# A change to a kernel

A Trainium2 kernel in raw Bass. Each change is traced through the code before it is run; then its result is given, and at the end why.

## The inputs

From the reference program:

~~~python
kernel_name = 'mk_prb_d1_jaxref_r4_5739b7'
~~~

The reference program's inputs, by name, type and shape:

~~~text
L0_attn_x: float32 [2, 4096, 256]
L0_attn_W_qkv: float32 [256, 768]
L0_attn_b_qkv: float32 [768]
L0_ffn_W_exp: float32 [256, 1024]
L0_ffn_b_exp: float32 [1024]
L0_ffn_up_weights: float32 [10, 512, 2, 2]
L0_ffn_up_bias: float32 [1024]
L0_ffn_down_weights: float32 [10, 512, 2, 2]
L0_ffn_W_con: float32 [1024, 256]
L0_ffn_b_con: float32 [256]
L0_ffn_down_bias: float32 [256]
~~~

## The kernel

This version passes the check below. Parts that the changes do not touch are left out, as marked.

~~~python
from contextlib import ExitStack
from itertools import accumulate
import concourse.bass as bass
from concourse import mybir
F32 = mybir.dt.float32
BF16 = mybir.dt.bfloat16
F32R = mybir.dt.float32r
ALU = mybir.AluOpType
ACT = mybir.ActivationFunctionType
AX_X = mybir.AxisListType.X
P = 128
BANK = 512
EPS = 1e-5
HEADS = 16
class Chain:
    def __init__(self, engine, sem, done=0):
        self.engine, self.sem, self.done = engine, sem, done
    def __call__(self, instruction):
        self.done = self.done + 1
        instruction.then_inc(self.sem, 1)
        self.engine.wait_ge(self.sem, self.done)
def attention_and_butterfly_ffn(nc, x, w_qkv, b_qk_columns, b_v, w_exp, b_exp, up_planes, up_bias_columns, down_planes,
                                w_con_t, b_con, down_bias, out):
    B, N, D = x.shape
    HD = D // HEADS
    KD = D // P
    TILES = B * N // P
    CT = BANK // P
    CHUNKS = TILES // CT
    HID = w_exp.shape[1]
    HT = HID // P
    STAGES = up_planes.shape[0]
    PAIRS = HID // 2
    QB = 2048
    SUPER = B * N * HEADS // QB
    QG = QB // BANK
    QT = QB // P
    KT = N // P
    PARTS = 2
    ROWS = 3 * HD
    VW = 32
    MAX_PARTS = 2
    HALF_N = N // 2
    HALF_P = P // 2
    UNITS = KT // 2
    EXPS = QG * KT
    PIECES = N // BANK
    TILES_ALL = SUPER * QT
    UNITS_ALL = SUPER * UNITS
    TURN_TILE = 1
    AHEAD = QT + 3
# ... lines 52 to 60 stand in the diff
    diff_dram = nc.dram_tensor("k_difference_parts", [PARTS, B * D, BANK], F32, kind="Internal").ap()
    v_dram = nc.dram_tensor("v_columns", [CHUNKS, P, CT, D], F32, kind="Internal").ap()
    xnt_dram = nc.dram_tensor("xn_transposed", [P, KD, B * N], F32, kind="Internal").ap()
    x_tiles = x.rearrange("b (t p) d -> p (b t) d", p=P)
    out_tiles = out.rearrange("b (t p) d -> p (b t) d", p=P)
    with ExitStack() as ctx:
        before_ffn = ctx.enter_context(ExitStack())
        def sb(name, shape, dt=F32, until=ctx):
            return until.enter_context(nc.sbuf_tensor(name, shape, dt))
        def sem(name):
            return ctx.enter_context(nc.semaphore(name))
        psum = ctx.enter_context(nc.psum_tensor("psum", [P, 8, BANK], F32))
        y = sb("y", [P, TILES, D])
# ... lines 74 to 79 left out
        q_rows = [sb(f"q_rows{n}", [P, QB], F32R) for n in range(3)]
        k_rows = [sb("k_rows0", [P, HALF_N], F32R)]
        bias_up = sb("bias_up", [P, 2, HT])
        k_diff = [sb("k_diff0", [P, BANK], F32R, until=before_ffn)]
# ... lines 84 to 86 left out
        k_minus = sb("k_minus", [P, 2, BANK], F32R, until=prepare)
        wqkv_high = sb("wqkv_high", [P, KD, 3 * D], F32R, until=prepare)
        wqkv_low = sb("wqkv_low", [P, KD, 3 * D], F32R, until=prepare)
        xt_high = sb("xt_high", [P, 2 * KD, BANK], F32R, until=prepare)
        xt_low = sb("xt_low", [P, 2 * KD, BANK], F32R, until=prepare)
        nbias = sb("nbias", [P, 2, CT], until=prepare)
        bqk = sb("bqk", [P, 2 * KD], until=prepare)
        bv = sb("bv", [P, D], until=prepare)
        btail = sb("btail", [P, 2, D], until=prepare)
        stats = sb("stats", [P, 2 * CT, 6], until=prepare)
        mv = sb("mv", [P, 2 * CT, 2], until=prepare)
        std = sb("std", [P, 2, CT], until=prepare)
        rstd = sb("rstd", [P, 2, CT], until=prepare)
        eps = sb("eps", [P, 1], until=prepare)
        wait_slot = sb("wait_slot", [P, 1], until=prepare)
        xn = sb("xn", [P, 2 * CT, D], until=prepare)
        xnt = sb("xnt", [P, 2 * KD, BANK], until=prepare)
        v_sb = sb("v_sb", [P, 2, CT, D], until=prepare)
        wqkv = v_sb[:, :, :, :].rearrange("p a t d -> p (a t d)")[:, 0:KD * 3 * D].rearrange("p (k n) -> p k n", k=KD)
        parts = sb("parts", [P, 2 * KD * PARTS, BANK], F32R, until=prepare)
        k_kept = sb("k_kept", [P, KD, BANK], until=prepare)
        diff_parts = sb("diff_parts", [P, KD * PARTS, BANK], F32R, until=prepare)
# ... lines 109 to 111 left out
        def load_q(sp, head, half, slot, halves=(0, 1)):
            rows = bass.ds(HD * head, HD)
            for lower in (HALF_P * n for n in halves):
                for first, part in enumerate((0, 0, 1)):
                    src = q_dram[part, rows, QB * half:QB * half + QB]
                    dst = q_rows[slot][lower + HD * first:lower + HD * first + HD, :].bitcast(F32)
                    sp.dma_start(dst, src).then_inc(s_q[slot], 16)
        def load_k(sp, head, slot, halves=(0, 1), difference=True):
            rows = bass.ds(HD * head, HD)
            for half in halves:
                for first, part in enumerate((0, 1, 0)):
                    src = k_dram[part, rows, HALF_N * half:HALF_N * half + HALF_N]
                    lower = HALF_P * half + HD * first
                    sp.dma_start(k_rows[slot][lower:lower + HD, :].bitcast(F32), src).then_inc(s_k[slot], 16)
            for first, part in enumerate((0, 1, 0)) if difference else ():
                lower = HALF_P + HD * first
                sp.dma_start(k_diff[slot][lower:lower + HD, :].bitcast(F32), diff_dram[part, rows, :]).then_inc(s_k[slot], 16)
        ps_xt, ps_qk, ps_v = psum[:, 0:2, :], psum[:, 2:6, :], psum[:, 6:8, :]
# ... lines 130 to 158 left out
        def from_chunk(m):
            return ps_qk[:, m, :].rearrange("p (k t) -> p k t", t=QT) if m < KD else ps_qk[:, m, :]
        def in_chunk_order(m, dst):
            return dst.rearrange("p (t k) -> p k t", t=QT) if m < KD else dst
        def chunk_loop(step):
            for c in range(CHUNKS):
                step(c, c // 2, c % 2, min(c, 2), CHUNKS - c)
        IN_ROW = CHUNKS // B
        DIFF_FROM, DIFF_TO = IN_ROW - 2, IN_ROW - 1
        with nc.Block() as block:
            @block.gpsimd
            def _(pool):
# ... lines 171 to 180 left out
                nc.gpsimd.tensor_tensor(btail[:, 0, :], btail[:, 0, :], btail[:, 1, :], ALU.add).then_inc(s_res, 1)
                pool.wait_ge(s_res, 1)
                tail_bias = btail[:, 0, :].unsqueeze(1).to_broadcast([P, CT, D])
                with pool.Fori(0, CHUNKS) as c:
                    pool.wait_ge(s_xn, CT * c + CT)
                    tiles = y[:, bass.ds(CT * c, CT), :]
                    nc.gpsimd.tensor_tensor(tiles, tiles, tail_bias, ALU.add).then_inc(s_res, 1)
            @block.sync
            def _(sp):
# ... lines 190 to 199 left out
                def step(c, i, p, before, left):
# ... lines 201 to 206 left out
                    sp.dma_start(xnt_dram[:, :, bass.ds(BANK * c, BANK)], xnt[:, KD * p:KD * p + KD, :]).then_inc(s_xt_out[p], 16)
                    for m in range(2 * KD):
                        sp.wait_ge(s_parts, 2 * KD * c + m + 1)
                        rows = bass.ds(D * b + P * (m % KD), P)
                        dst = (q_dram if m < KD else k_dram)[:, rows, bass.ds(BANK * of_row, BANK)]
                        sp.dma_start(dst.rearrange("n r k -> r n k"), parts[:, PARTS * m:PARTS * m + PARTS, :].bitcast(F32))\
                          .then_inc(s_parts_out[m], 16)
                    if of_row == DIFF_TO:
                        for k in range(KD):
                            sp.wait_ge(s_diff_low, KD * b + k + 1)
                            rows = bass.ds(D * b + P * k, P)
                            sp.dma_start(diff_dram[:, rows, :].rearrange("n r k -> r n k"),
# ... lines 219 to 229 left out
                chunk_loop(step)
            @block.scalar
            def _(act):
# ... lines 233 to 261 left out
                def step(c, i, p, before, left):
# ... lines 263 to 273 left out
                    if left == 1:
                        act.wait_ge(s_k[0], 16 * K_LOADS)
                        for lower in (0, HALF_P):
                            keys = k_rows[0][lower:lower + ROWS, :].rearrange("p (c two k) -> p c two k", two=2, k=BANK)
                            nc.scalar.activation(k_minus[lower:lower + ROWS, :, :], keys[:, :, 1, :], ACT.Copy, scale=-1.0)\
# ... lines 279 to 286 left out
                chunk_loop(step)
            @block.vector
            def _(dve):
# ... lines 290 to 301 left out
                def scale_mean(c, p):
# ... lines 303 to 305 left out
                    nc.vector.reciprocal(rstd[:, p, :], std[:, p, :]).then_inc(s_rstd, 1)
                    dve.wait_ge(s_rstd, c + 1)
                    nc.vector.scalar_tensor_tensor(nbias[:, p, :], mv[:, CT * p:CT * p + CT, 0], -1.0, rstd[:, p, :],
                                                   ALU.mult, ALU.mult).then_inc(s_nbias, 1)
# ... lines 310 to 325 left out
                bv_pair = bv[:, :].unsqueeze(1).to_broadcast([P, 2, D])
                def low_part(c, m):
                    dve.wait_ge(s_high, 2 * KD * c + m + 1)
                    high = in_chunk_order(m, parts[:, PARTS * m, :].bitcast(F32))
                    nc.vector.scalar_tensor_tensor(in_chunk_order(m, parts[:, PARTS * m + 1, :]), from_chunk(m),
                                                   bqk[:, m:m + 1], high, ALU.add, ALU.subtract).then_inc(s_parts, 1)
                def step(c, i, p, before, left):
# ... lines 333 to 360 left out
                    for t in range(2):
                        dve.wait_ge(s_v_ps, 2 * c + t + 1)
                        nc.vector.tensor_tensor(v_sb[:, p, 2 * t:2 * t + 2, :], ps_v[:, t, :].rearrange("p (t d) -> p t d", t=2),
                                                bv_pair, ALU.add)\
                          .then_inc(s_v, 1)
                chunk_loop(step)
            @block.tensor
            def _(pe):
                def transposes(c, p, first=False):
# ... lines 370 to 373 left out
                    for k in range(KD):
                        for t in range(CT):
                            last = nc.tensor.transpose(ps_xt[:, k, P * t:P * t + P],
                                                       xn[:, CT * p + t, P * k:P * k + P], ident[:, :])
                    last.then_inc(s_xt_ps, 1)
# ... lines 379 to 381 left out
                def step(c, i, p, before, left):
# ... lines 383 to 387 left out
                    for m in range(2 * KD):
                        if m == KD and left > 1:
                            transposes(c + 1, 1 - p)
                        for n, (w, x, k) in enumerate(passes):
                            last = nc.tensor.matmul(ps_qk[:, m, :], w[:, k, P * m:P * m + P], x[:, KD * p + k, :],
                                                    start=(n == 0), stop=(n == len(passes) - 1))
                        last.then_inc(s_qk_ps, 1)
                    if before:
                        pe.wait_ge(s_v, 2 * c)
                    for t in range(CT):
                        for n, (w, x, k) in enumerate(passes):
                            last = nc.tensor.matmul(ps_v[:, t // 2, (t % 2) * D:(t % 2) * D + D],
                                                    x[:, KD * p + k, P * t:P * t + P],
                                                    w[:, k, 2 * D:3 * D], start=(n == 0), stop=(n == len(passes) - 1))
                        if t % 2:
                            last.then_inc(s_v_ps, 1)
                chunk_loop(step)
        prepare.close()
        probs = sb("probs", [P, 4, QG * BANK], until=before_ffn)
        maxima = sb("maxima", [P, 2, QT * COLUMNS], until=before_ffn)
        v_cols = sb("v_cols", [P, 2 * KT, VW], until=before_ffn)
# ... lines 409 to 422 stand in the diff
        hidden_high = sb("hidden_high", [P, HT, BANK], F32R)
        hidden_low = sb("hidden_low", [P, HT, BANK], F32R)
        up_to_planes = sb("up_to_planes", [P, BEFORE_PLANES])
# ... lines 426 to 437 stand in the diff
            n = len(by_vector)
# ... lines 439 to 445 stand in the diff
        for n in range(PAIRED):
            for i in range(0, PAIRS_OF_TILE, 2):
                for what in ("apart", "second"):
                    for pair in (i, i + 1):
                        use((n, what, pair), what == "second")
        use((PAIRED, DIFFERENCE), False)
        for n in range(PAIRED, TILES_ALL + TURN_TILE + 1):
            if n % QT == TURN_TILE:
                use(("neg", n // QT - 1), True)
            for j in range(PIECES if n < TILES_ALL else 0):
                if j != DIFFERENCE:
                    use((n, j), True)
                elif n + 1 < TILES_ALL:
                    use((n + 1, j), False)
        vector_uses, scalar_uses = list(accumulate(by_vector)), list(accumulate(by_scalar))
        def region(n):
            return psum[:, bank_of[n], :]
        def spilled(n):
            return PAIRS_OF_TILE * PAIRED + n - PAIRED + 1
# ... lines 465 to 468 left out
        s_set = sem("constants_set")
        s_region = sem("region_multiplied")
        s_region_free = sem("region_reduced")
        s_diff_ps = sem("difference_multiplied")
        s_spilled = sem("difference_rectified")
        s_fin = sem("maxima_finished")
# ... lines 475 to 482 stand in the diff
        s_wld = sem("ffn_weights_loaded")
        s_fold = sem("pool_chain")
        FIN = 3
        s_bup = sem("up_bias_loaded")
        s_wt_ps = sem("w_down_transposed")
        s_wt_high = sem("w_down_high_parts")
# ... lines 489 to 494 left out
        w_down_high, w_down_low = (rows[:, :].rearrange("p (m d) -> p m d", m=HT) for rows in (q_rows[2], k_rows[0]))
        ps_h = psum[:, 0:4, :]
        ps_d = psum[:, 4:8, :]
# ... lines 498 to 506 left out
        s_out = sem("out_stored")
        def ffn_loop(engine, step):
            for p in range(2):
                step(p, 0, p, p == 0)
            with engine.Fori(1, CHUNKS // 2) as i:
                for p in range(2):
# ... lines 513 to 519 stand in the diff
            for p in range(2):
                engine.wait_ge(s_v_out[p], 16 * CHUNKS // 2)
                engine.wait_ge(s_xt_out[p], 16 * CHUNKS // 2)
        with nc.Block() as block:
            @block.gpsimd
            def _(pool):
                wait_for_stores(pool)
                nc.gpsimd.memset(probs[0:MAX_PARTS, 2, :], 1.0).then_inc(s_ones, 1)
                ones = Chain(pool, s_set)
                ones(nc.gpsimd.memset(v_cols[:, :, HD:HD + 1], 1.0))
                ones(nc.gpsimd.memset(v_cols[:, :, HD + 1:VW], 0.0))
                chain = Chain(pool, s_fold)
                chain(nc.gpsimd.memset(w_up[:, 2, :], 0.0))
# ... lines 533 to 535 left out
                turns = [(w_up, 3, up_planes, s) for s in range(STAGES)]
                turns += [(w_down_t, KD, down_planes, s) for s in reversed(range(STAGES))]
                rows_of_turns = [(n, r) for n, turn in enumerate(turns) for r in range(turn[1])]
                mult, add = ALU.mult, ALU.add
                def load_planes(n):
                    _, _, src, s = turns[n]
# ... lines 542 to 548 stand in the diff
                    a, b = pair[:, r, :, 0, :], pair[:, r, :, 1, :]
                    def plane(to, of):
                        index = 2 * of + to if down else 2 * to + of
# ... lines 552 to 558 stand in the diff
                            if n == 0:
                                pool.wait_ge(s_wld, 48)
# ... lines 561 to 588 stand in the diff
                def load_v(n, slot):
                    b, head = divmod(n, HEADS)
                    for c in range(IN_ROW):
                        src = v_dram[IN_ROW * b + c, :, :, HD * head:HD * head + HD]
                        at = KT * slot + CT * c
                        sp.dma_start(v_cols[:, at:at + CT, 0:HD], src).then_inc(s_vc[slot], 16)
                def place_neg(m):
                    sp.wait_ge(s_region_free, vector_uses[use_of["neg", m]])
                    for lower in (0, HALF_P):
                        dst = q_rows[m % 4][lower + ROWS:lower + ROWS + MAX_PARTS, :].bitcast(F32)
# ... lines 599 to 602 left out
                for slot in range(2):
                    for lower in (0, HALF_P):
                        dst = k_rows[slot][lower + ROWS:lower + ROWS + MAX_PARTS, :].bitcast(F32)
                        sp.dma_start(dst, probs[0:MAX_PARTS, 2, :]).then_inc(s_ones_in, 16)
# ... lines 607 to 609 left out
                for s in range(SUPER):
                    head, more = s // 2 + 1, s + 2 < SUPER
                    if s > 0:
                        sp.wait_ge(s_exp, EXPS * s)
                    if more:
                        load_q(sp, head, s % 2, (s + 2) % 4)
# ... lines 616 to 622 stand in the diff
                sp.dma_start(bias_up[:, 0, :], up_bias_columns).then_inc(s_bup, 16)
                sp.wait_ge(s_neg_in, 2 * 16 * SUPER)
                sp.wait_ge(s_ones_in, 16 * 4)
                for n in range(4):
                    sp.wait_ge(s_q[n], 16 * LOADS * SUPER // 4)
                for n in range(2):
                    sp.wait_ge(s_k[n], 16 * K_LOADS * SUPER // 4)
                    sp.wait_ge(s_vc[n], 16 * IN_ROW * SUPER // 4)
                def load(c, p):
                    sp.dma_start(xnt2[:, KD * p:KD * p + KD, :], xnt_dram[:, :, bass.ds(BANK * c, BANK)]).then_inc(s_xnt2[p], 16)
# ... lines 633 to 635 left out
                def step(c, p, more=True):
# ... lines 637 to 642 left out
                with sp.Fori(0, CHUNKS // 2 - 1) as i:
                    for p in range(2):
                        step(2 * i + p, p)
                for p in range(2):
                    step(CHUNKS - 2 + p, p, more=False)
                sp.wait_ge(s_out, 16 * CHUNKS)
                for p in range(2):
                    sp.wait_ge(s_xnt2[p], 16 * CHUNKS // 2)
            @block.scalar
            def _(act):
# ... lines 653 to 662 stand in the diff
                    if nth >= QG:
                        act.wait_ge(s_region_free, vector_uses[use_of[(nth - QG) // PAIRS_OF_TILE, "second",
                                                                      (nth - QG) % PAIRS_OF_TILE]])
                    nc.scalar.activation(probs[:, 1, BANK * (nth % QG):BANK * (nth % QG) + BANK],
                                         region(use_of[n, "apart", i]), ACT.Relu).then_inc(s_spilled, 1)
                def rectify(n):
                    act.wait_ge(s_diff_ps, spilled(n))
                    if n >= PAIRED + 2:
                        act.wait_ge(s_region_free, vector_uses[use_of[n - 2, MERGED]])
                    nc.scalar.activation(spill[:, n % 2, :], region(use_of[n, DIFFERENCE]), ACT.Relu).then_inc(s_spilled, 1)
                for n in range(PAIRED):
                    for i in range(PAIRS_OF_TILE):
                        rectify_pair(n, i)
                for n in range(PAIRED, AHEAD):
                    rectify(n)
                act.wait_ge(s_ones_in, 16 * 4)
                act.wait_ge(s_region_free, vector_uses[use_of[PAIRED - 1, "second", PAIRS_OF_TILE - 1]])
                for r in range(QG):
                    exp(0, r)
                rectify(AHEAD)
                for r in range(QG, 2 * QG):
                    exp(0, r)
                for u in range(UNITS_ALL):
                    if u + 1 < UNITS_ALL:
                        for r in range(QG):
                            exp(u + 1, r)
                    if u + AHEAD + 1 < TILES_ALL:
                        rectify(u + AHEAD + 1)
                    if u + 1 < UNITS_ALL:
                        for r in range(QG, 2 * QG):
# ... lines 693 to 699 stand in the diff
                        if not first or m >= 2:
                            act.wait_ge(s_h_low, HT * c + m - 1)
                        nc.scalar.activation(gelus[:, m % 2, :], ps_h[:, m % 4, :], ACT.Gelu,
                                             bias=bias_up[:, 1, m:m + 1]).then_inc(s_h, 1)
                        act.wait_ge(s_h, HT * c + m + 1)
                        nc.scalar.copy(hidden_high[:, m, :], gelus[:, m % 2, :]).then_inc(s_h_high, 1)
                ffn_loop(act, step)
            @block.vector
            def _(dve):
                def reduce_piece(n, j):
                    use = use_of[n, j]
                    column = COLUMNS * (n % QT) + j - (j > DIFFERENCE)
                    largest = maxima[:, n // QT % 2, column:column + 1]
                    if j == MERGED:
                        dve.wait_ge(s_spilled, spilled(n))
                        dve.wait_ge(s_region, vector_uses[use])
                        nc.vector.tensor_tensor_reduce(merged[:, :], region(use), spill[:, n % 2, :], 1.0, LOWEST,
                                                       ALU.add, ALU.max, accum_out=largest).then_inc(s_region_free, 1)
# ... lines 718 to 720 left out
                def reduce_pair(n, i):
                    use, nth = use_of[n, "second", i], PAIRS_OF_TILE * n + i
                    column = COLUMNS * (n % QT) + i
                    dve.wait_ge(s_spilled, nth + 1)
                    dve.wait_ge(s_region, vector_uses[use])
                    at = 2 * BANK + BANK // 2 * (nth % QG)
                    largest_of_pair = probs[:, 0, at:at + BANK // 2].bitcast(BF16)
                    nc.vector.tensor_tensor_reduce(largest_of_pair, region(use), probs[:, 1, BANK * (nth % QG):BANK * (nth % QG) + BANK],
                                                   1.0, LOWEST, ALU.add, ALU.max,
                                                   accum_out=maxima[:, n // QT % 2, column:column + 1]).then_inc(s_region_free, 1)
                def negate(m):
                    dve.wait_ge(s_region_free, vector_uses[use_of[(QT - 1, "second", PAIRS_OF_TILE - 1) if m == 0 else
                                                                  (QT * m + QT - 1, PIECES - 1)]])
                    nc.vector.tensor_reduce(neg_max[:, :], maxima[:, m % 2, :].rearrange("p (t r) -> p t r", t=QT),
                                            axis=AX_X, op=ALU.max, negate=True).then_inc(s_fin, 1)
                def high_part(m):
                    dve.wait_ge(s_fin, FIN * m + 1)
                    nc.vector.tensor_copy(neg_parts[:, 0:QT], neg_max[:, :]).then_inc(s_fin, 1)
                def low_part(m):
                    dve.wait_ge(s_fin, FIN * m + 2)
                    nc.vector.tensor_tensor(neg_parts[:, QT:2 * QT], neg_max[:, :], neg_parts[:, 0:QT],
                                            ALU.subtract).then_inc(s_fin, 1)
                def copy_rows(m):
                    use = use_of["neg", m]
                    if m > 0:
                        dve.wait_ge(s_neg_in, 2 * 16 * m)
                    dve.wait_ge(s_region, vector_uses[use])
# ... lines 748 to 760 stand in the diff
                        dve.wait_ge(s_score, 2 * QG * LAST)
                    nc.vector.tensor_copy(w_up_high[:, k, :], w_up[:, k, :]).then_inc(s_wu_high, 1)
                    dve.wait_ge(s_wu_high, k + 1)
                    nc.vector.tensor_tensor(w_up_low[:, k, :], w_up[:, k, :], w_up_high[:, k, :].bitcast(F32),
                                            ALU.subtract).then_inc(s_wu, 1)
                def split_w_down(m):
# ... lines 767 to 771 left out
                def add_bias():
                    dve.wait_ge(s_bup, 16)
                    dve.wait_ge(s_bias_ps, 1)
                    nc.vector.tensor_tensor(bias_up[:, 1, :], bias_up[:, 0, :], psum[:, 4, 0:HT], ALU.add).then_inc(s_bias, 1)
                def split_xn(c, i, p):
                    slot = slice(KD * p, KD * p + KD)
                    dve.wait_ge(s_xnt2[p], 16 * (i + 1))
                    nc.vector.tensor_copy(xn_high[:, slot, :], xnt2[:, slot, :]).then_inc(s_xp_high, 1)
                    dve.wait_ge(s_xp_high, c + 1)
                    nc.vector.tensor_tensor(xn_low[:, slot, :], xnt2[:, slot, :], xn_high[:, slot, :].bitcast(F32),
                                            ALU.subtract).then_inc(s_xp, 1)
                nc.vector.memset(maxima[:, :, :], LOWEST).then_inc(s_lowest, 1)
                dve.wait_ge(s_lowest, 1)
                for n in range(TILES_ALL + AHEAD + 1):
                    m, t = divmod(n, QT)
                    s, u = divmod(n - AHEAD, QT)
                    if m > 0 and t == TURN_TILE and m <= SUPER:
                        copy_rows(m - 1)
                    for j in range(PIECES):
                        if n < PAIRED:
                            if j % 2 == 0:
                                reduce_pair(n, j // 2)
                        elif n < TILES_ALL and j != DIFFERENCE:
                            reduce_piece(n, j)
                        if 0 < m <= SUPER and t == 0:
                            if j == 1:
                                negate(m - 1)
                            if j == 2:
# ... lines 800 to 806 stand in the diff
                    if s == SUPER - 1 and u < HT:
                        split_w_down(u)
                    if s == SUPER - 1 and u == HT + 1:
                        add_bias()
                    if s == SUPER - 1 and u == HT + 3:
                        split_xn(0, 0, 0)
                    if s >= 0 and u == QT - 1:
                        turn(s)
                def step(c, i, p, left):
# ... lines 816 to 823 left out
                    nc.vector.tensor_tensor(tiles, ps_d[:, :, 0:D], tiles, ALU.add).then_inc(s_d, 1)
                dve.wait_ge(s_evac, SUPER)
                with dve.Fori(0, CHUNKS // 2 - 1) as i:
                    for p in range(2):
                        step(2 * i + p, i, p, 2)
                for p in range(2):
                    step(CHUNKS - 2 + p, CHUNKS // 2 - 1, p, 2 - p)
            @block.tensor
            def _(pe):
# ... lines 833 to 838 left out
                def pairs(n, i):
                    m, t = divmod(n, QT)
                    if t == 0 and i == 0:
                        pe.wait_ge(s_q[m], 16 * LOADS)
                    for what, keys, second in (("apart", k_rows[0], 0), ("apart", k_minus, 1), ("second", k_rows[0], 1)):
                        for pair in (i, i + 1):
                            half, two = PAIR[pair]
                            lower, at = HALF_P * half, BANK * (2 * two + second)
                            rows = slice(lower, lower + ROWS)
                            operand = k_minus[rows, two, :] if keys is k_minus else keys[rows, at:at + BANK]
                            if keys is not k_minus:
                                free_region(use_of[n, what, pair])
                            last = nc.tensor.matmul(region(use_of[n, what, pair]), q_rows[m][lower:lower + ROWS, P * t:P * t + P],
                                                    operand, start=keys is not k_minus, stop=what == "second" or keys is k_minus)
                            if what == "second":
                                last.then_inc(s_region, 1)
                            elif keys is k_minus:
                                last.then_inc(s_diff_ps, 1)
                def piece(n, j):
                    if j == DIFFERENCE:
                        n += 1
                    if n >= TILES_ALL:
                        return
                    m, t = divmod(n, QT)
                    if t == 0 and j == DIFFERENCE:
                        pe.wait_ge(s_q[m % 4], 16 * LOADS * (m // 4 + 1))
                        pe.wait_ge(s_k[m // 2 % 2], 16 * K_LOADS * (m // 4 + 1))
                    half, chunk = PIECE[j]
                    lower, at = HALF_P * half, m // 2 % 2
                    keys = k_diff[at] if j == DIFFERENCE else k_rows[at][:, BANK * chunk:BANK * chunk + BANK]
                    free_region(use_of[n, j])
                    nc.tensor.matmul(region(use_of[n, j]), q_rows[m % 4][lower:lower + ROWS, P * t:P * t + P],
                                     keys[lower:lower + ROWS, :], start=True, stop=True)\
                      .then_inc(s_diff_ps if j == DIFFERENCE else s_region, 1)
                def neg_to_rows(m):
# ... lines 874 to 876 left out
                    turned = region(use)[0:MAX_PARTS * QT, 0:P // 2].bitcast(BF16)
                    nc.tensor.transpose(turned, neg_parts[:, :], ident_bf[:, :]).then_inc(s_region, 1)
                def score(u, r):
                    if u >= UNITS_ALL:
                        return
                    s, e = u // UNITS, 2 * QG * u + r
# ... lines 883 to 907 stand in the diff
                    for i in range(0, PAIRS_OF_TILE, 2):
                        pairs(n, i)
                def turn_weights(m):
                    if m == 0:
                        pe.wait_ge(s_evac, SUPER - 2)
                        pe.wait_ge(s_region_free, vector_uses[use_of["neg", SUPER - 1]])
                    if m >= 3:
                        pe.wait_ge(s_wt, m - 2)
                    for k in range(KD):
                        last = nc.tensor.transpose(turned_weights(m)[:, P * k:P * k + P], w_down_t[:, k, P * m:P * m + P], ident[:, :])
                    last.then_inc(s_wt_ps, 1)
                def turn_bias():
                    pe.wait_ge(s_wt, HT)
                    for n in range(HT):
                        last = nc.tensor.matmul(psum[:, 4, n:n + 1], w_up[0:1, 2, P * n:P * n + P], one[0:1, 0:1],
                                                start=True, stop=True)
                    last.then_inc(s_bias_ps, 1)
                piece(PAIRED - 1, DIFFERENCE)
                for n in range(PAIRED, AHEAD):
                    if n == QT + TURN_TILE:
                        neg_to_rows(0)
                    for j in range(PIECES):
                        piece(n, j)
                    if n == AHEAD - 2:
                        pe.wait_ge(s_ones_in, 16 * 4)
                        pe.wait_ge(s_region_free, PAIRS_OF_TILE * PAIRED)
                        pe.wait_ge(s_spilled, PAIRS_OF_TILE * PAIRED)
                        for r in range(QG):
                            score(0, r)
                for r in range(QG, 2 * QG):
                    score(0, r)
                pe.wait_ge(s_set, 2)
                for u in range(UNITS_ALL):
# ... lines 941 to 964 stand in the diff
                        turn_bias()
                pe.wait_ge(s_wt, HT)
                pe.wait_ge(s_wu, KD)
                def up(c, i, p, first):
                    pe.wait_ge(s_xp, c + 1)
                    for m in range(HT):
# ... lines 971 to 975 left out
                                  for w, x in ((w_up_high, xn_high), (w_up_low, xn_high), (w_up_high, xn_low))]
                        for n, (w, x, k) in enumerate(passes):
                            last = nc.tensor.matmul(ps_h[:, m % 4, :], w[:, k, P * m:P * m + P], x[:, KD * p + k, :],
                                                    start=(n == 0), stop=(n == len(passes) - 1))
                        last.then_inc(s_h_ps, 1)
                def down(c, p, first):
# ... lines 982 to 988 stand in the diff
                        for t in range(CT):
                            for n, (h, w) in enumerate(((hidden_high, w_down_high), (hidden_low, w_down_high),
                                                        (hidden_high, w_down_low))):
                                last = nc.tensor.matmul(ps_d[:, t, 0:D], h[:, m, P * t:P * t + P], w[:, m, :],
                                                        start=(m == 0 and n == 0), stop=(m == HT - 1 and n == 2))
                    last.then_inc(s_d_ps, 1)
                def step(c, i, p, first):
                    up(c, i, p, first)
                    down(c, p, first)
                ffn_loop(pe, step)
def kernel(L0_attn_x, L0_attn_W_qkv, L0_attn_b_qkv, L0_ffn_W_exp, L0_ffn_b_exp, L0_ffn_up_weights, L0_ffn_up_bias,
# ... lines 1000 to 1007 left out
    D = L0_attn_x.shape[-1]
    data = {
        "x": np.asarray(L0_attn_x), "w_qkv": np.asarray(L0_attn_W_qkv), "b_qk_columns": columns(L0_attn_b_qkv[:2 * D]),
        "b_v": np.asarray(L0_attn_b_qkv[2 * D:]),
# ... lines 1012 to 1019 left out
    for name, a in data.items():
        a = np.ascontiguousarray(a)
        arrays[f"in_{name}"] = a
        args.append(nc.dram_tensor(f"in_{name}", a.shape, mybir.dt.from_np(a.dtype), kind="ExternalInput").ap())
# ... lines 1024 to 1028 left out
~~~

## The check

Each version is built for the chip and then run in the instruction-level simulator with its race detector on. The run must end, and the outputs must be finite and agree with the reference within bounds. A version can fail by a data race, a semaphore race, a deadlock, NaN or inf, wrong values, a read of memory that it has not written, or a refusal by the build. The simulator fills memory that was never written with NaN and refuses most reads of bytes that still belong to an earlier tile. The race detector takes semaphore waits and drains, with what follows from them, as order. Queue order serves between TensorE's matmuls and transposes, except in the row-tile case below; on another engine it does not order a compute instruction's write after an earlier compute instruction's read, whatever the distance. It also counts as data races, when nothing orders them, two engines on one PSUM bank and 32-partition quadrant, reads included; two matmuls from different row tiles of one tiling mode into one bank and quadrant; and two Pool instructions in which different Q7 cores both read or both write the same 16 partitions, the cores being counted from each operand's start partition. A wait on an engine's compute instruction covers its earlier compute instructions. Most reads of SBUF or PSUM bytes last written under another tensor's name are refused, padding included.

## Change 1, to the kernel above

~~~diff
--- before.py
+++ after.py
@@ -52,9 +52,10 @@
     COLUMNS = PIECES - 1
     PAIRS_OF_TILE = PIECES // 2
     PAIRED = QT + TURN_TILE
-    WEIGHT_OPS = 36
+    FOLD_OPS = 7
+    WEIGHT_OPS = 6 * FOLD_OPS
     LOWEST = -3.4e38
-    BEFORE_PLANES = (BANK + 4 * QB + 2 * QT * COLUMNS + 2 * KT * VW + QB + HALF_N + BANK + QT * VW + QT
+    BEFORE_PLANES = (BANK + 4 * QB + 2 * QT * COLUMNS + 2 * KT * VW + QB + HALF_N + BANK + 2 * QT * VW + QT
                      + MAX_PARTS * QT // 2 + P + QT + 2 * BANK) - (2 * BANK + 2 * HT * BANK)
     q_dram = nc.dram_tensor("q_parts", [PARTS, B * D, N], F32, kind="Internal").ap()
     k_dram = nc.dram_tensor("k_parts", [PARTS, B * D, N], F32, kind="Internal").ap()
@@ -409,14 +410,14 @@
         q_rows += [sb("q_rows3", [P, QB], F32R, until=before_ffn)]
         k_rows += [sb("k_rows1", [P, HALF_N], F32R, until=before_ffn)]
         k_diff += [sb("k_diff1", [P, BANK], F32R, until=before_ffn)]
-        o_t = sb("o_t", [P, QT, VW], until=before_ffn)
+        o_t = [sb(f"o_t{n}", [P, QT, VW], until=before_ffn) for n in range(2)]
         neg_max = sb("neg_max", [P, QT], until=before_ffn)
         neg_parts = sb("neg_parts", [P, MAX_PARTS * QT], BF16, until=before_ffn)
         neg_rows = sb("neg_rows", [MAX_PARTS * QT, P], F32R, until=before_ffn)
         recip = sb("recip", [P, QT], until=before_ffn)
         spill = sb("spill", [P, 2, BANK], until=before_ffn)
         planes = sb("planes", [P, 2, 4, PAIRS], until=before_ffn)
-        fold = sb("fold", [P, 3, PAIRS], until=before_ffn)
+        fold = sb("fold", [P, 2, PAIRS], until=before_ffn)
         merged = sb("merged", [P, BANK], BF16, until=before_ffn)
         before_ffn.close()
         gelus = sb("gelus", [P, 2, BANK])
@@ -426,12 +427,12 @@
         xn_high = sb("xn_high", [P, 2 * KD, BANK], F32R)
         xn_low = sb("xn_low", [P, 2 * KD, BANK], F32R)
         xnt2 = w_up[:, 0:KD, :].rearrange("p r (two n) -> p (r two) n", two=2)
-        ps_s = psum[:, 0:4, :]
-        ps_max = psum[:, 4:7, :]
-        ps_o = psum[:, 7, :]
-        PIECE = [(1, 0), (1, 1), (0, 0), (1, 2), (0, 1), (0, 2), (1, 3), (0, 3)]
-        DIFFERENCE, MERGED = 3, 6
-        SCORE = [(r // 2 % 2, 2 * (r // 4) + r % 2) for r in range(2 * QG)]
+        SCORE_BANKS, REGION_BANKS = 3, 3
+        ps_s = psum[:, 0:SCORE_BANKS, :]
+        ps_o = [psum[:, SCORE_BANKS + REGION_BANKS + n, :] for n in range(2)]
+        PIECE = [(1, 0), (1, 1), (0, 0), (0, 1), (1, 2), (1, 3), (0, 2), (0, 3)]
+        DIFFERENCE, MERGED = 4, 5
+        SCORE = [(1 - r // 2 % 2, 2 * (r // 4) + r % 2) for r in range(2 * QG)]
         LAST_OF_HALF = [max(r for r in range(2 * QG) if SCORE[r][0] == h) for h in range(2)]
         use_of, by_vector, by_scalar, bank_of, use_before, last_in = {}, [], [], [], [], {}
         def use(what, vector):
@@ -439,7 +440,7 @@
             use_of[what] = n
             by_vector.append(int(vector))
             by_scalar.append(int(not vector))
-            bank_of.append(n % 7 if n < 2 * PAIRS_OF_TILE * PAIRED else 4 + n % 3)
+            bank_of.append(n % 7 if n < 2 * PAIRS_OF_TILE * PAIRED else SCORE_BANKS + n % REGION_BANKS)
             use_before.append(last_in.get(bank_of[n]))
             last_in[bank_of[n]] = n
         PAIR = [(1, 0), (0, 0), (1, 1), (0, 1)]
@@ -475,8 +476,9 @@
         s_neg_in = sem("neg_rows_in_place")
         s_score = sem("scores_multiplied")
         s_exp = sem("exps_done")
-        s_pv = sem("probs_used")
+        s_pv = [sem(f"probs_used_in_rows_of_half{n}") for n in range(2)]
         s_o_free = sem("sums_transposed")
+        s_o_whole = sem("sums_of_both_row_halves")
         s_recip = sem("sums_inverted")
         s_evac = sem("sums_added")
         s_plane = [sem(f"planes_loaded{n}") for n in range(2)]
@@ -513,7 +515,7 @@
                     step(2 * i + p, i, p, False)
         LAST = UNITS_ALL - UNITS
         def turned_weights(m):
-            return psum[:, 4 + m % 3, 0:D]
+            return psum[:, SCORE_BANKS + m % REGION_BANKS, 0:D]
         def wait_for_stores(engine):
             for m in range(2 * KD):
                 engine.wait_ge(s_parts_out[m], 16 * CHUNKS)
@@ -542,7 +544,7 @@
                     flat = src[s].rearrange("a b k -> (a b k)")
                     pool.dma_start(planes[:, n % 2, :, :].rearrange("p a k -> p (a k)"), row(flat)).then_inc(s_plane[n % 2], 16)
                 def fold_weights(k):
-                    n, r = rows_of_turns[k // 6]
+                    n, r = rows_of_turns[k // FOLD_OPS]
                     w, _, _, s = turns[n]
                     stride, down = 2 ** s, w is w_down_t
                     pair = w[:, :, :].rearrange("p r (n two s) -> p r n two s", two=2, s=stride)
@@ -552,7 +554,8 @@
                         return planes[:, n % 2, index, :].rearrange("p (n s) -> p n s", s=stride)
                     def tmp(q):
                         return fold[:, q, :].rearrange("p (n s) -> p n s", s=stride)
-                    if k % 6 == 0:
+                    step = k % FOLD_OPS
+                    if step == 0:
                         if r == 0:
                             if n + 1 < len(turns):
                                 load_planes(n + 1)
@@ -561,28 +564,35 @@
                             pool.wait_ge(s_plane[n % 2], 16 * (n // 2 + 1))
                         nc.gpsimd.tensor_tensor(tmp(0), a, plane(0, 0), mult).then_inc(s_fold, 1)
                         chain.done += 1
-                    if k % 6 == 1:
-                        nc.gpsimd.tensor_tensor(tmp(1), b, plane(0, 1), mult).then_inc(s_fold, 1)
+                    if step == 1:
+                        chain(nc.gpsimd.tensor_tensor(tmp(1), b, plane(0, 1), mult))
+                    if step == 2:
+                        chain(nc.gpsimd.tensor_tensor(tmp(1), tmp(0), tmp(1), add))
+                    if step == 3:
+                        nc.gpsimd.tensor_tensor(tmp(0), a, plane(1, 0), mult).then_inc(s_fold, 1)
                         chain.done += 1
-                    if k % 6 == 2:
-                        chain(nc.gpsimd.tensor_tensor(tmp(2), a, plane(1, 0), mult))
-                    if k % 6 == 3:
-                        chain(nc.gpsimd.tensor_tensor(a, tmp(0), tmp(1), add))
-                    if k % 6 == 4:
-                        chain(nc.gpsimd.tensor_tensor(tmp(0), b, plane(1, 1), mult))
-                    if k % 6 == 5:
-                        chain(nc.gpsimd.tensor_tensor(b, tmp(2), tmp(0), add))
-                def scale_and_add(s):
+                    if step == 4:
+                        chain(nc.gpsimd.tensor_tensor(b, b, plane(1, 1), mult))
+                    if step == 5:
+                        nc.gpsimd.tensor_tensor(b, tmp(0), b, add).then_inc(s_fold, 1)
+                        chain.done += 1
+                    if step == 6:
+                        chain(nc.gpsimd.tensor_copy(a, tmp(1)))
+                def join_and_scale(s):
+                    whole = o_t[0][:, :, 0:HD + 1]
+                    pool.wait_ge(s_o_free, 2 * s + 2)
+                    nc.gpsimd.tensor_tensor(whole, whole, o_t[1][:, :, 0:HD + 1], ALU.add).then_inc(s_o_whole, 1)
+                    pool.wait_ge(s_o_whole, s + 1)
                     pool.wait_ge(s_recip, s + 1)
-                    dims = o_t[:, :, 0:HD]
+                    dims = o_t[0][:, :, 0:HD]
                     chain(nc.gpsimd.tensor_tensor(dims, dims, recip[:, :].unsqueeze(2).to_broadcast([P, QT, HD]), ALU.mult))
                     dst = y[:, s:s + 1, :].rearrange("p o (t d) -> p (o t) d", d=HD)
                     nc.gpsimd.tensor_tensor(dst, dst, dims, ALU.add).then_inc(s_evac, 1)
                 load_planes(0)
                 for s in range(SUPER):
-                    for k in range(WEIGHT_OPS * s, min(WEIGHT_OPS * s + WEIGHT_OPS, 6 * len(rows_of_turns))):
+                    for k in range(WEIGHT_OPS * s, min(WEIGHT_OPS * s + WEIGHT_OPS, FOLD_OPS * len(rows_of_turns))):
                         fold_weights(k)
-                    scale_and_add(s)
+                    join_and_scale(s)
                 pool.wait_ge(s_evac, SUPER)
             @block.sync
             def _(sp):
@@ -616,7 +626,8 @@
                     if more and s % 2 == 0:
                         load_k(sp, head, head % 2)
                         if s > 0:
-                            sp.wait_ge(s_pv, KT * s)
+                            for n in range(2):
+                                sp.wait_ge(s_pv[n], KT * s)
                         load_v(head, head % 2)
                     if s + 1 < SUPER:
                         place_neg(s + 1)
@@ -653,10 +664,11 @@
                 def exp(u, r):
                     half, g = SCORE[r]
                     if g == 0 and u >= 2:
-                        act.wait_ge(s_pv, 2 * (u - 2) + half + 1)
+                        for n in range(2):
+                            act.wait_ge(s_pv[n], 2 * (u - 2) + 2 - half)
                     act.wait_ge(s_score, 2 * QG * u + r + 1)
                     nc.scalar.activation(probs[:, 2 * (u % 2) + half, BANK * g:BANK * g + BANK],
-                                         ps_s[:, r % 4, :], ACT.Exp).then_inc(s_exp, 1)
+                                         ps_s[:, (2 * QG * u + r) % SCORE_BANKS, :], ACT.Exp).then_inc(s_exp, 1)
                 def rectify_pair(n, i):
                     nth = PAIRS_OF_TILE * n + i
                     act.wait_ge(s_diff_ps, nth + 1)
@@ -693,7 +705,8 @@
                             exp(u + 1, r)
                 nc.scalar.activation(warm[0:1, 1:2], one[0:1, 0:1], ACT.Gelu)
                 act.wait_ge(s_bias, 1)
-                act.wait_ge(s_pv, 2 * UNITS_ALL)
+                for n in range(2):
+                    act.wait_ge(s_pv[n], 2 * UNITS_ALL)
                 def step(c, i, p, first):
                     for m in range(HT):
                         act.wait_ge(s_h_ps, HT * c + m + 1)
@@ -748,13 +761,14 @@
                     turned = region(use)[0:MAX_PARTS * QT, 0:P // 2].bitcast(BF16)
                     nc.vector.tensor_copy(neg_rows[:, :], turned).then_inc(s_region_free, 1)
                 def turn(s):
-                    dve.wait_ge(s_pv, KT * s + KT)
                     if s > 0:
                         dve.wait_ge(s_evac, s)
-                    nc.vector.transpose(o_t[:, :, :].rearrange("p t v -> p (t v)"), ps_o).then_inc(s_o_free, 1)
+                    for n in range(2):
+                        dve.wait_ge(s_pv[n], KT * s + KT)
+                        nc.vector.transpose(o_t[n][:, :, :].rearrange("p t v -> p (t v)"), ps_o[n]).then_inc(s_o_free, 1)
                 def invert(s):
-                    dve.wait_ge(s_o_free, s + 1)
-                    nc.vector.reciprocal(recip[:, :], o_t[:, :, HD]).then_inc(s_recip, 1)
+                    dve.wait_ge(s_o_whole, s + 1)
+                    nc.vector.reciprocal(recip[:, :], o_t[0][:, :, HD]).then_inc(s_recip, 1)
                 def split_w_up(k):
                     if k == 0:
                         dve.wait_ge(s_evac, SUPER - 2)
@@ -800,7 +814,7 @@
                                 high_part(m - 1)
                             if j == 4:
                                 low_part(m - 1)
-                        if s > 0 and u == 0 and j == 1:
+                        if s > 0 and u == 1 and j == 1:
                             invert(s - 1)
                     if s == SUPER - 1 and u < KD:
                         split_w_up(u)
@@ -883,25 +897,26 @@
                     half, g = SCORE[r]
                     if u % UNITS == 0 and r == 0:
                         pe.wait_ge(s_neg_in, 2 * 16 * (s + 1))
-                    if e >= 4:
-                        pe.wait_ge(s_exp, e - 3)
+                    if e >= SCORE_BANKS:
+                        pe.wait_ge(s_exp, e - SCORE_BANKS + 1)
                     lower, key = HALF_P * half, P * (u % UNITS)
-                    nc.tensor.matmul(ps_s[:, r % 4, :], k_rows[s // 2 % 2][lower:lower + ROWS + MAX_PARTS, key:key + P],
+                    nc.tensor.matmul(ps_s[:, e % SCORE_BANKS, :], k_rows[s // 2 % 2][lower:lower + ROWS + MAX_PARTS, key:key + P],
                                      q_rows[s % 4][lower:lower + ROWS + MAX_PARTS, BANK * g:BANK * g + BANK],
                                      start=True, stop=True).then_inc(s_score, 1)
-                def sums(u, half):
+                def sums(u, half, n):
                     s, at = divmod(u, UNITS)
                     head = s // 2
-                    if at == 0 and half == 0:
+                    rows = slice(HALF_P * n, HALF_P * n + HALF_P)
+                    if at == 0 and half == 1:
                         if s > 0:
-                            pe.wait_ge(s_o_free, s)
+                            pe.wait_ge(s_o_free, 2 * (s - 1) + n + 1)
                         pe.wait_ge(s_vc[head % 2], 16 * IN_ROW * (head // 2 + 1))
                     pe.wait_ge(s_exp, 2 * QG * u + LAST_OF_HALF[half] + 1)
                     for g in range(QG):
-                        last = nc.tensor.matmul(ps_o[VW * g:VW * g + VW, :], v_cols[:, KT * (head % 2) + UNITS * half + at, :],
-                                                probs[:, 2 * (u % 2) + half, BANK * g:BANK * g + BANK],
-                                                start=(at == 0 and half == 0), stop=(at == UNITS - 1 and half == 1))
-                    last.then_inc(s_pv, 1)
+                        last = nc.tensor.matmul(ps_o[n][VW * g:VW * g + VW, :], v_cols[rows, KT * (head % 2) + UNITS * half + at, :],
+                                                probs[rows, 2 * (u % 2) + half, BANK * g:BANK * g + BANK],
+                                                start=(at == 0 and half == 1), stop=(at == UNITS - 1 and half == 0))
+                    last.then_inc(s_pv[n], 1)
                 pe.wait_ge(s_k[0], 16 * K_LOADS)
                 pe.wait_ge(s_minus, 2)
                 for n in range(PAIRED):
@@ -941,24 +956,12 @@
                     n = u + AHEAD
                     if n % QT == TURN_TILE and n // QT <= SUPER:
                         neg_to_rows(n // QT - 1)
-                    piece(n, 0)
-                    score(u + 1, 0)
-                    piece(n, 1)
-                    score(u + 1, 1)
-                    score(u + 1, 2)
-                    piece(n, 2)
-                    score(u + 1, 3)
-                    sums(u, 0)
-                    piece(n, 3)
-                    piece(n, 4)
-                    score(u + 1, 4)
-                    score(u + 1, 5)
-                    piece(n, 5)
-                    score(u + 1, 6)
-                    score(u + 1, 7)
-                    piece(n, 6)
-                    piece(n, 7)
-                    sums(u, 1)
+                    for quarter in range(4):
+                        sums(u, 1 - quarter // 2, quarter % 2)
+                        piece(n, 2 * quarter)
+                        score(u + 1, 2 * quarter)
+                        piece(n, 2 * quarter + 1)
+                        score(u + 1, 2 * quarter + 1)
                     if LAST <= u < LAST + HT:
                         turn_weights(u - LAST)
                     if u == LAST + HT + 1:
@@ -982,7 +985,7 @@
                     if not first:
                         pe.wait_ge(s_d, c)
                     else:
-                        pe.wait_ge(s_o_free, SUPER)
+                        pe.wait_ge(s_o_free, 2 * SUPER)
                         pe.wait_ge(s_bias, 1)
                     for m in range(HT):
                         pe.wait_ge(s_h_low, HT * c + m + 1)
~~~

### Trace

1. Hunks in order.
 - Constants: `FOLD_OPS = 7`, `WEIGHT_OPS` 36→42, `BEFORE_PLANES` gains `QT * VW`.
 - SBUF: `o_t` becomes two tensors, `fold` drops from 3 to 2 slots.
 - PSUM: scores in banks 0-2, regions 3-5, `ps_o` in 6 and 7; `PIECE`, `DIFFERENCE`, `MERGED` and `SCORE` are reordered; `bank_of` follows.
 - Semaphores: `s_pv` becomes a list of two, `s_o_whole` is new.
 - `turned_weights` moves to banks 3-5.
 - Pool: a seven-step fold; `join_and_scale` adds the two `o_t` and then scales.
 - SP: `load_v` waits on both `s_pv`.
 - ACT: `exp` waits on both and reads bank `e % 3`; the wait before the Gelu loop covers both.
 - DVE: `turn` makes two transposes, `invert` waits on `s_o_whole`, and its call moves from `u == 0` to `u == 1`.
 - PE: `score` and `sums` are rewritten, the unit body becomes a loop over quarters, and `down` waits on `2 * SUPER`.

2. Shapes. `w_down_high` views `q_rows[2]` of 2048 words as `(m d)`. HD = 16, D = 256, KD = 2, HT = 8, HID = 1024, N = 4096 fit the printed views. So QT = 16, KT = 32, UNITS = 16, PIECES = 8, AHEAD = 19, PAIRED = 17, TILES_ALL = 16·SUPER. These serve as working numbers; the steps below mainly use the names.

3. Space. `o_t` grows by 512 words and `fold` shrinks by 512, so the sum is unchanged. `planes` moves up 512 words and `BEFORE_PLANES` moves by the same amount, so `xn_high` and `xn_low` (2048 words each) still land on `planes` (4096 words). This closes.

4. Fold steps: can Pool run ahead of itself? Step 0 writes tmp(0) without a wait. Step 1 writes tmp(1), and its `chain` waits for a count that includes step 0. Step 2 reads both after that. Step 3 writes tmp(0) from `a`, step 4 rewrites `b` and waits for both, step 5 does `b = tmp(0) + b`, and step 6 copies tmp(1) into `a` and waits for both. Steps 3/4 and 5/6 share no written bytes. The old `a` is read in steps 0 and 3 before step 6 writes it; the old `b` is read in step 1 before step 4. The arithmetic is the same, and 42 is six whole rows, so no row is split.

5. Banks at the handover. Paired uses take `n % 7`, so bank 6 is a region bank first and `ps_o[0]` later. Before `score(0, 0)`, PE waits `s_region_free >= PAIRS_OF_TILE * PAIRED` and the same count of `s_spilled`. All DVE and ACT reads of paired regions are then over, in banks 0-2 and 6 alike. Later regions in banks 3-5 go through `free_region` and `use_before`.

6. Use order. `use` is called for j = 0..7 with `(n + 1, DIFFERENCE)` at j = 4; PE issues pieces 0..7 in each unit in that order, and `neg_to_rows` precedes them as the "neg" use does. DVE reduces 0, 1, 2, 3, 5, 6, 7. The counts agree.

7. Quarter loop: can PE and ACT block each other? In unit u, `score(u+1, 3)` precedes `piece(n, 4)`, which feeds `rectify(u+AHEAD+1)`. ACT does exps 0-3, that rectify, then exps 4-7. `score(u+1, 7)` needs `s_exp >= e - 2`, so exp 4 is its last, and the rectify before it has its input from piece 4. `piece(n, 7)` reuses the difference bank, freed by the same rectify. At the start, the last rectify ahead of exp(0, 0) is `rectify(18)`, whose difference comes from n = 17. No cycle here.

8. `probs` reuse. `sums` goes half 1 then half 0, so `s_pv[n]` is 2u+1 and then 2u+2. `exp` waits `2 * (u - 2) + 2 - half` on both n, which is 2(u-2)+1 for half 1 and 2(u-2)+2 for half 0. Correct. `sums` waits exp r = 5 for half 1 and r = 7 for half 0, the values of `LAST_OF_HALF`.

9. Row tiles. `sums` uses rows 0-63 into bank 6 and rows 64-127 into bank 7. The Trainium skill's PSUM page says that different row tiles may not access one bank at once; here each row half keeps its own bank. Each head half begins with `s_o_free >= 2(s-1)+n+1`, behind the DVE transpose of that bank.

10. Does the sums hand-over finish for each s? `turn(s)` increments `s_o_free` to 2s+2; Pool joins and sets `s_o_whole` to s+1; then `pool.wait_ge(s_recip, s + 1)`. `s_recip` comes only from `invert`. For s = 0 the call is `invert(s - 1)` in the DVE pass with (s, u) = (1, 1), n = 19 + 17 = 36. It waits `s_o_whole >= 1`, met by Pool. A middle trip is the same, and the following `turn` waits `s_evac >= s` at u = 15, after that pass.

11. Last trip: is there a pass with (s, u) = (SUPER, 1)? The loop is `for n in range(TILES_ALL + AHEAD + 1)`, unchanged by the diff. Its last n is TILES_ALL + AHEAD, so `divmod(n - AHEAD, QT)` = divmod(16·SUPER, 16) = (SUPER, 0). The old condition `u == 0` ran `invert(SUPER - 1)` exactly there. The new `if s > 0 and u == 1 and j == 1` would need n = TILES_ALL + AHEAD + 1, one past the end. The last call made is `invert(SUPER - 2)`, at s = SUPER - 1, u = 1, so `s_recip` stops at SUPER - 1.

12. Is there another call? The printed DVE loop body after it ends in `split_w_up`, `split_w_down`, `add_bias`, `split_xn` and `turn`. After the loop DVE goes straight to `dve.wait_ge(s_evac, SUPER)`; the left-out lines of the DVE `step` run only after that. Pool in `join_and_scale(SUPER - 1)` stands at `s_recip >= SUPER`, so `s_evac` stays at SUPER - 1. DVE waits for Pool, and Pool waits for an instruction that DVE never issues.

13. Remaining places. `ps_h` now includes region bank 3, but PE waits `s_wt >= HT` before `up`, behind the last reads of `turned_weights`. `down` waits `s_o_free >= 2 * SUPER` before banks 6-7. `join_and_scale` writes `o_t[0]` dims only after `s_recip`, so behind DVE's read of column HD. No earlier race shows.

14. Forecast: the missing last `invert` is certain on every schedule and leaves DVE and Pool stuck at the end of attention. The run should hang.

Verdict before the run: it deadlocks (chance of passing: 3 in 100).

### Result

The version deadlocked.

~~~text
DeadlockException: Deadlock detected!
simulate(): machine quiescent with 33 timeline(s) still parked — deadlock:
  core 0 I-28471: parked on SemWait { wait: SyncWait { sync_type: semaphore, id: 180, ant_name: Some("hidden_split"), wait_mode: sem_ge_imm, wait_value: Some(1), wait_reg: None }, receive_overhead_ns: 8 }
  core 0 I-3438: parked on SemWait { wait: SyncWait { sync_type: semaphore, id: 159, ant_name: Some("sums_inverted"), wait_mode: sem_ge_imm, wait_value: Some(64), wait_reg: None }, receive_overhead_ns: 35 }
  core 0 I-45052: parked on SemWait { wait: SyncWait { sync_type: semaphore, id: 160, ant_name: Some("sums_added"), wait_mode: sem_ge_imm, wait_value: Some(64), wait_reg: None }, receive_overhead_ns: 11 }
  core 0 I-99234: parked on SemWait { wait: SyncWait { sync_type: semaphore, id: 178, ant_name: Some("gelu_done"), wait_mode: sem_ge_imm, wait_value: Some(3), wait_reg: None }, receive_overhead_ns: 29 }
[cut]
~~~

## Trying a fix

Steps 11 and 12 of the trace found this fault: with `SUPER` = 64, Pool is parked on "sums_inverted" at 64 and DVE on "sums_added" at 64. One repair is to add the pass with `(s, u)` = (64, 1): the range grows by one and the delayed `invert` stays.

~~~diff
--- before.py
+++ after.py
@@ -797,5 +797,5 @@
                 nc.vector.memset(maxima[:, :, :], LOWEST).then_inc(s_lowest, 1)
                 dve.wait_ge(s_lowest, 1)
-                for n in range(TILES_ALL + AHEAD + 1):
+                for n in range(TILES_ALL + AHEAD + 2):
                     m, t = divmod(n, QT)
                     s, u = divmod(n - AHEAD, QT)
~~~

The added pass calls only `invert(SUPER - 1)`: its m exceeds `SUPER`, and every weight or bias call asks for s = `SUPER - 1`, while `turn` asks for u = 15. Pool then gets its 64th `s_recip` and DVE its 64th `s_evac`. The risk is a race or wrong value in the feed-forward part, which the deadlock hid; the moved banks and the fold order show none, so a pass is likely. Chance of passing: 88 in 100.

The patched version passed the check.

The run confirms the cause: with one more trip every wait is met and the outputs agree with the reference; the patched version was not run on a chip. The patch cures the fault at its source, since the missing `reciprocal` is now issued. Its only new wait is the one inside the missing `invert` call; it keeps the move of `invert` to `u == 1`, and gives up no part of the change. No other fault shows in the printed lines.

## Why change 1 failed

The rule that decides the case comes from the code: a wait for a count is met only if that many increments are issued, and `s_recip` is incremented only in `invert`. Before the change, `u == 0` placed the last call in the last pass of the loop, n = 1043, so the range had nothing to spare. A chip would hang too: the Trainium skill's page on debugging hangs names unsatisfiable semaphore waits as a cause.

The trace in hindsight. Step 11 decided it, with step 12 ruling out another call. One step is false in a side point. Step 13: "`join_and_scale` writes `o_t[0]` dims only after `s_recip`". The join itself writes `whole`, columns 0 to HD, before its `s_recip` wait; the earlier `reciprocal` read, that of `invert(s - 1)`, is covered by Pool's own wait `s_recip >= s` in `join_and_scale(s - 1)`. Steps 5 and 7 lean on the left-out body of `free_region`, and step 13 on the left-out `split_w_down` lines for `s_wt`. In the patched version, one loop trip longer, the simulator reported no race and no deadlock in what steps 4 to 10 and 13 examine.

To carry over. When a call in a software-pipelined loop is moved to a later slot, compute the loop's last index and check that the last call still falls inside the range, by counting its increments against the final wait.
